# Routed-expert rows gathered together with their attention base from a second DRAM table, replacing the late base gathers and some accumulating scatters

A Trainium2 kernel in raw Bass, reviewed for correctness before it was run.

## The reference

~~~python
import numpy as np
import jax
import jax.numpy as jnp
def _softmax(x, axis=-1):
    return jax.nn.softmax(x, axis=axis)
def _gelu(x):
    return jax.nn.gelu(x, approximate=True)
def _silu(x):
    return jax.nn.silu(x)
def _sigmoid(x):
    return jax.nn.sigmoid(x)
def _layernorm(x, axis=-1, eps=1e-05):
    m = jnp.mean(x, axis=axis, keepdims=True)
    v = jnp.var(x, axis=axis, keepdims=True)
    return (x - m) / jnp.sqrt(v + eps)
def _scatter_add(tgt, idx, src, axis=0):
    return tgt.at[idx].add(src)
def _segment_sum(src, seg, n):
    return jax.ops.segment_sum(src, seg, n)
kernel_name = 'mk_prb_d1_jaxref_r8_f8fe02'
def setup_inputs(seed: int=0):
    np.random.seed(seed)
    _w = jnp.asarray
    def _L0_attn_setup():
        import jax, jax.numpy as jnp
        import numpy as np
        B, N, D = (2, 1024, 128)
        H = 16
        HD = D // H
        EPS = 1e-06
        def _feature_map(a):
            return jax.nn.elu(a) + 1.0
        key = jax.random.key(seed)
        ks = jax.random.split(key, 5)
        scale = 1.0 / np.sqrt(D)
        return {'x': jax.random.normal(ks[0], (B, N, D), dtype=jnp.float32), 'Wq': jax.random.normal(ks[1], (D, D), dtype=jnp.float32) * scale, 'Wk': jax.random.normal(ks[2], (D, D), dtype=jnp.float32) * scale, 'Wv': jax.random.normal(ks[3], (D, D), dtype=jnp.float32) * scale, 'Wo': jax.random.normal(ks[4], (D, D), dtype=jnp.float32) * scale}
    _L0_attn_in = _L0_attn_setup()
    def _L0_ffn_setup():
        import jax, jax.numpy as jnp
        import numpy as np
        E, D, F = (8, 128, 512)
        B, S = (4, 256)
        def _layernorm(x, g, b, eps=1e-05):
            mu = jnp.mean(x, axis=-1, keepdims=True)
            var = jnp.var(x, axis=-1, keepdims=True)
            return (x - mu) * jax.lax.rsqrt(var + eps) * g + b
        key = jax.random.key(seed)
        ks = jax.random.split(key, 5)
        return {'input_features': jax.random.normal(ks[0], (B, S, D), jnp.float32), 'centroids': jax.random.normal(ks[1], (E, D), jnp.float32) * 0.1, 'ln_g': jnp.ones((E, D), jnp.float32), 'ln_b': jnp.zeros((E, D), jnp.float32), 'w1': jax.random.normal(ks[2], (E, F, D), jnp.float32) * (1.0 / np.sqrt(D).astype(np.float32)), 'b1': jnp.zeros((E, F), jnp.float32), 'w2': jax.random.normal(ks[3], (E, D, F), jnp.float32) * (1.0 / np.sqrt(F).astype(np.float32)), 'b2': jnp.zeros((E, D), jnp.float32)}
    _L0_ffn_in = _L0_ffn_setup()
    _d = {'L0_attn_x': _L0_attn_in['x'], 'L0_attn_Wq': _L0_attn_in['Wq'], 'L0_attn_Wk': _L0_attn_in['Wk'], 'L0_attn_Wv': _L0_attn_in['Wv'], 'L0_attn_Wo': _L0_attn_in['Wo'], 'L0_ffn_centroids': _L0_ffn_in['centroids'], 'L0_ffn_ln_g': _L0_ffn_in['ln_g'], 'L0_ffn_ln_b': _L0_ffn_in['ln_b'], 'L0_ffn_w1': _L0_ffn_in['w1'], 'L0_ffn_b1': _L0_ffn_in['b1'], 'L0_ffn_w2': _L0_ffn_in['w2'], 'L0_ffn_b2': _L0_ffn_in['b2']}
    _x0 = _d['L0_attn_x']
    _d['L0_attn_x'] = jax.random.normal(jax.random.fold_in(jax.random.key(seed), 1), (16, 256, 128), dtype=_x0.dtype)
    del _x0
    return _d
def reference(L0_attn_x, L0_attn_Wq, L0_attn_Wk, L0_attn_Wv, L0_attn_Wo, L0_ffn_centroids, L0_ffn_ln_g, L0_ffn_ln_b, L0_ffn_w1, L0_ffn_b1, L0_ffn_w2, L0_ffn_b2):
    def _L0_attn_ref(x, Wq, Wk, Wv, Wo):
        import jax, jax.numpy as jnp
        import numpy as np
        B, N, D = (2, 1024, 128)
        H = 16
        HD = D // H
        EPS = 1e-06
        def _feature_map(a):
            return jax.nn.elu(a) + 1.0
        b, n, d = x.shape
        q = _feature_map((x @ Wq.T).reshape(b, n, H, HD))
        k = _feature_map((x @ Wk.T).reshape(b, n, H, HD))
        v = (x @ Wv.T).reshape(b, n, H, HD)
        kv = jnp.einsum('bnhd,bnhm->bhdm', k, v)
        k_sum = k.sum(axis=1)
        numerator = jnp.einsum('bnhd,bhdm->bnhm', q, kv)
        denominator = jnp.einsum('bnhd,bhd->bnh', q, k_sum)[..., None]
        out = numerator / (denominator + EPS)
        out = out.reshape(b, n, d)
        return out @ Wo.T
    def _L0_ffn_ref(input_features, centroids, ln_g, ln_b, w1, b1, w2, b2):
        import jax, jax.numpy as jnp
        import numpy as np
        E, D, F = (8, 128, 512)
        B, S = (4, 256)
        def _layernorm(x, g, b, eps=1e-05):
            mu = jnp.mean(x, axis=-1, keepdims=True)
            var = jnp.var(x, axis=-1, keepdims=True)
            return (x - mu) * jax.lax.rsqrt(var + eps) * g + b
        Bf, Sf, Df = input_features.shape
        x = input_features.reshape(-1, Df)
        aff = x @ centroids.T
        assign = jnp.argmax(aff, axis=1)
        order = jnp.argsort(assign)
        xs = x[order]
        es = assign[order]
        alpha = jax.nn.sigmoid(jnp.take_along_axis(aff[order], es[:, None], axis=1))
        nE = centroids.shape[0]
        y = jnp.zeros_like(xs)
        for e in range(nE):
            h = _layernorm(xs, ln_g[e], ln_b[e])
            h = jax.nn.relu(h @ w1[e].T + b1[e])
            ye = xs + h @ w2[e].T + b2[e]
            y = y + jnp.where((es == e)[:, None], ye, 0.0)
        out_sorted = alpha * y + (1.0 - alpha) * xs
        inv = jnp.argsort(order)
        return out_sorted[inv].reshape(Bf, Sf, Df)
    x = L0_attn_x
    xn = _layernorm(x, axis=-1)
    x = x + _L0_attn_ref(xn, L0_attn_Wq, L0_attn_Wk, L0_attn_Wv, L0_attn_Wo) + _L0_ffn_ref(xn, L0_ffn_centroids, L0_ffn_ln_g, L0_ffn_ln_b, L0_ffn_w1, L0_ffn_b1, L0_ffn_w2, L0_ffn_b2)
    return x
_drawn_inputs = setup_inputs
def setup_inputs(seed=0):
    import zlib
    import numpy as np
    out = dict(_drawn_inputs(seed))
    spreads = {'L0_ffn_ln_g': (1.0, 0.2),
     'L0_ffn_ln_b': (0.0, 0.276),
     'L0_ffn_b1': (0.0, 0.284),
     'L0_ffn_b2': (0.0, 0.1)}
    factors = {'L0_attn_Wq': 7.135, 'L0_attn_Wk': 3.773}
    for name, (base, spread) in spreads.items():
        noise = np.random.default_rng([zlib.crc32(name.encode()), seed]).standard_normal(out[name].shape)
        drawn = base * np.exp(spread * noise) if base else spread * noise
        out[name] = jnp.asarray(drawn.astype(out[name].dtype))
    for name, factor in factors.items():
        out[name] = (out[name] * factor).astype(out[name].dtype)
    return out
~~~

## The kernel before

This version passed the check below.

Parts that the change does not touch are left out, as marked.

~~~python
import concourse.bass as bass
from concourse import mybir
from contextlib import ExitStack
def linear_attention_and_routed_experts(
    nc, x_dram, wq_dram, wk_dram, wv_dram, wo_dram, cent_dram, g_dram, b_dram, w1_dram, b1_dram, w2_dram, b2_dram, out_dram,
):
    f32, bf16, f16, i32 = mybir.dt.float32, mybir.dt.bfloat16, mybir.dt.float16, mybir.dt.int32
    ALU = mybir.AluOpType
    ACT = mybir.ActivationFunctionType
    AX = mybir.AxisListType
    P = 128
    NB, NS, D = x_dram.shape
    NTOK = NB * NS
    NT = NTOK // P
    TB = NS // P
    _, FC, E = b1_dram.shape
    F = FC * P
    H = 16
    HD = D // H
    KVW = D + H
    NSTEP = NT + E - 1
    ZW = D + 4
    AT_C, AT_ALPHA = D, D + 1
    EPS_LN, EPS_ATT = 1e-5, 1e-6
    CHUNK = (0, 8, 20, 32)
    NCH = len(CHUNK) - 1
    TC = 12
    X_FIRST = 4
    TG = 4
    XN_ACT = (3, 2, 1)
    CHOOSE = (0, 16, 28, 32)
    STORES = 4
    NG = NT // TG
    LAG = 1
    V_BANKS = 3
    K_BANKS = 4
    TOKENS_AT = 10
    KV_PER_BANK = 3
    AHEAD = 4
    W1_RING = 8
    PARTS = 4
    TH = NT // PARTS
    PER_WORD = 3
    TURN = 3
    LOOK = 3
    ZT_RING = 3
    FFN_AT = NB
    G_TWO = (2, 5, 8, 11, 14)
    S_TWO = (3, 6)
    LATE = 3
    LATE_AT = 14
    PIECES = 8
    TP = NT // PIECES
    TO_TILES = 1.5 * P * 2.0 ** 23
    WORDS = NSTEP // PER_WORD
    assert D == P and TB == 2 and NSTEP == WORDS * PER_WORD and 8 * NT <= 256 and E == 8
    x_t = x_dram.rearrange("b (p j) d -> p b j d", p=P)
    out_t = out_dram.rearrange("b (p j) d -> p b j d", p=P)
    z_dram = nc.dram_tensor("z_rows", (NTOK, ZW), f32, kind="Internal").ap()
    z_t = z_dram.rearrange("(b p j) d -> p b j d", p=P, j=TB)
    out_rows = out_dram.rearrange("b n d -> (b n) d")
    ctx = ExitStack()
    with ctx:
        def sb(name, shape, dt=f32):
            return ctx.enter_context(nc.sbuf_tensor(name, shape, dt))
        def sem(name):
            return ctx.enter_context(nc.semaphore(name))
        bank = [ctx.enter_context(nc.psum_tensor(f"bank{i}", [P, 512], f32)) for i in range(8)]
        RANKS, TOKENS, KV = 7, 7, (5, 6, 4, 5, 6, 4)
        ZT, HT = 0, 5
        wq, wk, wo = (sb(n, [P, D]) for n in ("wq", "wk", "wo"))
        cent_wv = sb("cent_wv", [P, E + D])
        ln_g, ln_b = sb("ln_g", [P, E]), sb("ln_b", [P, E])
# ... lines 74 to 82 left out
        tile_start = sb("tile_start", [P, NT, NT], f16)
        start_row = sb("start_row", [P, NT], bf16)
        token_no = sb("token_no", [P, NT])
        token_half = sb("token_half", [P, NT], f16)
        rank_e = sb("rank_e", [P, E, NT])
        ones_f = sb("ones_f", [P, E * NT])
        reach = sb("reach", [P, NSTEP, E - 1])
        step_8 = sb("step_8", [1, NSTEP])
        step_pos = sb("step_pos", [P, NSTEP])
        place_in_word = sb("place_in_word", [1, PER_WORD])
        x = sb("x", [P, NT, D])
        xn = sb("xn", [P, NT, ZW])
        rows = sb("rows", [P, NT, ZW])
        xnT = sb("xnT", [P, NT * P])
        stats = sb("stats", [P, NT, 6])
        ms_a, ms_b = sb("ms_a", [P, 3, TC]), sb("ms_b", [P, 2, TC])
        mean = sb("mean", [P, NT])
        var_e = sb("var_e", [P, 2, NT])
        std = sb("std", [P, 2, NT])
        nw_a, nw_b = sb("nw_a", [P, 2, TC]), sb("nw_b", [P, 2, TC])
        rinv = sb("rinv", [P, 2, TC])
        rstd = sb("rstd", [P, 2, NT])
        shift = sb("shift", [P, NT])
        spread = sb("spread", [P, NT])
        warm = sb("warm", [P, 1])
# ... lines 108 to 119 left out
        tile_val = sb("tile_val", [P, NT, NT], f16)
        token_at = sb("token_at", [P, NT], i32)
        starts = sb("starts", [P, E - 1])
        past = sb("past", [P, NSTEP, E - 1])
        ex_f, row_pos, row_ex, own = (sb(n, [P, NSTEP]) for n in ("ex_f", "row_pos", "row_ex", "own"))
        code = sb("code", [1, NSTEP])
        code_p = sb("code_p", [1, NSTEP])
        word_f, word = sb("word_f", [1, WORDS]), sb("word", [1, WORDS], i32)
        v_all = sb("v_all", [P, NT, E + KVW])
        feat_k = sb("feat_k", [P, NT, D])
        w1_now = feat_k
        kv_all = sb("kv_all", [P, NB, KVW])
        k_neg, k_exp = sb("k_neg", [P, 2, TB * P]), sb("k_exp", [P, K_BANKS, TB * P])
        q_neg, q_exp = k_neg, k_exp
        feat_q = sb("feat_q", [P, 2, TB * P])
        den, rden = sb("den", [P, TB, H]), sb("rden", [P, TB, H])
        heads = sb("heads", [P, 2, TB, D])
        headsT = sb("headsT", [P, 2, TB * P])
        base_late = sb("base_late", [P, LATE, D])
        scaled = sb("scaled", [P, TURN, D])
        rowsT = xn
        zT = sb("zT", [P, ZT_RING, P])
        hT = sb("hT", [P, 2, F])
        weight = sb("weight", [P, 2, 1])
        y_own = sb("y_own", [P, 2, D])
        x_first_in = sem("x_first_in")
        x_in = [sem(f"x_in{c}") for c in range(NCH)]
        cent_wv_in, small_in, bias_in, attw_in, w2_in = (sem(n) for n in ("cent_wv_in", "small_in", "bias_in", "attw_in", "w2_in"))
        w1_in = [sem(f"w1_in{i}") for i in range(W1_RING)]
        z_out = sem("z_out")
        gather_in = [sem(f"gather_in{i}") for i in range(AHEAD)]
        base_in = [sem(f"base_in{i}") for i in range(LATE)]
        late_ready = sem("late_ready")
        base_out = sem("base_out")
        y_out = sem("y_out")
        const_step, const_ready, ident_ready = sem("const_step"), sem("const_ready"), sem("ident_ready")
        aug_ready, rows_ready, lane_full, starts_full = (
            sem(n) for n in ("aug_ready", "rows_ready", "lane_full", "starts_full"))
        stat_done, chain, var_ready, std_ready = sem("stat_done"), sem("chain"), sem("var_ready"), sem("std_ready")
        xn_by_dve, xn_by_act, rstd_ready = sem("xn_by_dve"), sem("xn_by_act"), sem("rstd_ready")
        xt_done, xnT_ready = sem("xt_done"), sem("xnT_ready")
        route, max_ready, sig_exp, chosen_ready, meta_ready = (
            sem(n) for n in ("route", "max_ready", "sig_exp", "chosen_ready", "meta_ready"))
        ranks_done, tok_done, index_ready, expert_ready = (sem(n) for n in ("ranks_done", "tok_done", "index_ready", "expert_ready"))
        lane_ready, tile_val_ready, own_ready = sem("lane_ready"), sem("tile_val_ready"), sem("own_ready")
        v_done, v_copied = sem("v_done"), sem("v_copied")
        k_done, k_neg_ready, k_exp_ready, k_summed, kv_done, kv_ready = (
            sem(n) for n in ("k_done", "k_neg_ready", "k_exp_ready", "k_summed", "kv_done", "kv_ready"))
        q_done, q_neg_ready, q_exp_ready, q_ready = (sem(n) for n in ("q_done", "q_neg_ready", "q_exp_ready", "q_ready"))
        num_done, den_ready, rden_ready, heads_ready = (sem(n) for n in ("num_done", "den_ready", "rden_ready", "heads_ready"))
        ht_done, ht_copied, att_done, base_ready = (sem(n) for n in ("ht_done", "ht_copied", "att_done", "base_ready"))
        scaled_ready = sem("scaled_ready")
        turn_done, rowsT_ready, zt_ready, h_done, h_ready, y_done, y_own_ready, weight_ready, y_ready = (
            sem(n) for n in ("turn_done", "rowsT_ready", "zt_ready", "h_done", "h_ready", "y_done", "y_own_ready", "weight_ready", "y_ready"))
        block = ctx.enter_context(nc.Block(no_gpsimd_drain=True))
        def chunk_of(t):
# ... lines 176 to 183 left out
        def q_bank(b):
            return bank[1 if b % 2 else 3]
        def num_bank(b):
            return bank[4 if b % 2 else 7]
        def out_bank(b):
            return bank[{NB - 3: 1, NB - 2: 4, NB - 1: 1}.get(b, 2 if b % 2 else 6)]
        def w1_place(s):
            return w1_now[:, s % W1_RING * FC:(s % W1_RING + 1) * FC, :]
        def one(v, i):
            return v[:, bass.ds(i, 1), 0:D].rearrange("p a d -> p (a d)")
        class Steps:
            def __init__(self, eng):
# ... lines 196 to 201 left out
            def expert(self, s):
                v, at = self.word(s)
                return (v >> at) & 7 if at else v & 7
            def tile(self, s):
                v, at = self.word(s)
                return (v >> (at + 3)) & 31
        @block.sync
        def _(sp):
            def load_x(first_t, last_t):
                pairs = slice(first_t // TB, last_t // TB)
                return sp.dma_start(x[:, first_t:last_t, :].rearrange("p (b j) d -> p b j d", j=TB), x_t[:, pairs, :, :])
            load_x(0, X_FIRST).then_inc(x_first_in, 16)
            for c in range(NCH):
                load_x(X_FIRST if c == 0 else CHUNK[c], CHUNK[c + 1]).then_inc(x_in[c], 16)
            sp.dma_start(cent_wv[:, 0:E], cent_dram).then_inc(cent_wv_in, 16)
            sp.dma_start(cent_wv[:, E:E + D], wv_dram).then_inc(cent_wv_in, 16)
            for dst, src in ((wk, wk_dram), (wq, wq_dram), (wo, wo_dram)):
                sp.dma_start(dst[:, :], src).then_inc(attw_in, 16)
            for dst, src in ((ln_g, g_dram), (ln_b, b_dram)):
                sp.dma_start(dst[:, :], src).then_inc(small_in, 16)
            sp.dma_start(b1[:, :, :], b1_dram).then_inc(bias_in, 16)
            sp.dma_start(b2[:, :], b2_dram.rearrange("e d -> (e d)").partition_broadcast(P)).then_inc(bias_in, 16)
            sp.dma_start(w2[:, :], w2_dram).then_inc(w2_in, 16)
            sp.wait_ge(aug_ready, 2)
            sp.wait_ge(meta_ready, 2)
            sp.wait_ge(xn_by_act, NG)
            sp.wait_ge(xn_by_dve, NG)
            for c in range(STORES):
                pairs = slice(c * NB // STORES, (c + 1) * NB // STORES)
                part = slice(c * NT // STORES, (c + 1) * NT // STORES)
                sp.dma_start(z_t[:, pairs, :, :], xn[:, part, :].rearrange("p (b j) d -> p b j d", j=TB)).then_inc(z_out, 16)
            def fetch_w1(s):
                e = steps.expert(s)
                wait_for(sp, h_done, s - W1_RING + 1)
                sp.dma_start(w1_place(s).rearrange("p c d -> p (c d)"), w1_dram[:, bass.ds(e * F, F)]).then_inc(w1_in[s % W1_RING], 16)
            def store_base(c):
                part = slice(c * TP, (c + 1) * TP)
                sp.wait_ge(base_ready, (c + 1) * TP // TB)
                sp.dma_start(out_t[:, c * TP // TB:(c + 1) * TP // TB, :, :],
                             x[:, part, :].rearrange("p (b j) d -> p b j d", j=TB)).then_inc(base_out, 16)
            sp.wait_ge(expert_ready, 1)
            sp.wait_ge(kv_done, NB)
            steps = Steps(sp)
            for s in range(W1_RING):
                fetch_w1(s)
            for c in range(PIECES):
                store_base(c)
            for s in range(W1_RING, NSTEP):
                fetch_w1(s)
            sp.wait_ge(base_out, 16 * PIECES)
            sp.wait_ge(y_out, 16 * NT)
        @block.gpsimd
        def _(pool):
# ... lines 255 to 260 left out
            g.memset(before[:, :], 1.0).then_inc(const_step, 1)
            pool.wait_ge(const_step, 3)
            g.affine_select(out=ident[:, :], in_=ident[:, :], compare_op=ALU.not_equal, fill=1.0, base=0,
                            pattern=[[-1, P]], channel_multiplier=1).then_inc(ident_ready, 1)
            for col, shape in ((head_mask[:, 0:D], [0, HD]), (head_mask[:, D:KVW], [0, 1])):
                pat = [[-HD, H], shape]
                v = col.rearrange("p (h j) -> p h j", h=H)
                g.affine_select(out=v, in_=v, compare_op=ALU.is_ge, fill=0.0, base=0,
                                pattern=pat, channel_multiplier=1).then_inc(const_step, 1)
            pool.wait_ge(const_step, 5)
            for col, shape in ((head_mask[:, 0:D], [0, HD]), (head_mask[:, D:KVW], [0, 1])):
                v = col.rearrange("p (h j) -> p h j", h=H)
# ... lines 273 to 278 left out
            g.memset(ones_f[:, :], 1.0).then_inc(const_ready, 1)
            g.memset(upto[:, 0:1], 0.0).then_inc(const_ready, 1)
            g.iota(token_no[:, :], pattern=[[NS, NB], [1, TB]], base=-(NTOK // 2), channel_multiplier=TB, **fine).then_inc(const_ready, 1)
            g.iota(reach[:, :, :], pattern=[[P, NSTEP], [-P, E - 1]], base=0, channel_multiplier=0, **fine).then_inc(const_ready, 1)
            g.iota(step_8[:, :], pattern=[[8, NSTEP]], base=0, channel_multiplier=0, **fine).then_inc(const_ready, 1)
            g.iota(step_pos[:, :], pattern=[[P, NSTEP]], base=0, channel_multiplier=1, **fine).then_inc(const_ready, 1)
            for j in range(PER_WORD):
                g.memset(place_in_word[:, j:j + 1], float(256 ** j)).then_inc(const_ready, 1)
            g.memset(v_all[:, :, E + D:E + KVW], 1.0).then_inc(aug_ready, 1)
            g.memset(xn[:, :, AT_ALPHA + 1:ZW], 0.0).then_inc(aug_ready, 1)
            def gather(t):
                wait_for(pool, gather_in[t % AHEAD], 16 * (t // AHEAD))
                g.indirect_dma_start(
                    out=rows[:, t, :], out_offset=None, in_=z_dram,
                    in_offset=bass.IndirectOffsetOnAxis(ap=token_at[:, t:t + 1], axis=0),
                ).then_inc(gather_in[t % AHEAD], 16)
            def gather_base(i):
                g.indirect_dma_start(
                    out=base_late[:, i, :], out_offset=None, in_=out_rows,
                    in_offset=bass.IndirectOffsetOnAxis(ap=token_at[:, NT - LATE + i:NT - LATE + i + 1], axis=0),
                ).then_inc(base_in[i], 16)
            def scatter_added(t):
                pool.wait_ge(y_ready, min(t + E, NSTEP))
                g.indirect_dma_start(
                    out=out_rows, out_offset=bass.IndirectOffsetOnAxis(ap=token_at[:, t:t + 1], axis=0),
                    in_=rows[:, t, 0:D], in_offset=None, compute_op=ALU.add,
                ).then_inc(y_out, 16)
            def scatter_whole(t):
                pool.wait_ge(y_ready, min(t + E, NSTEP))
                g.indirect_dma_start(
                    out=out_rows, out_offset=bass.IndirectOffsetOnAxis(ap=token_at[:, t:t + 1], axis=0),
                    in_=rows[:, t, 0:D], in_offset=None,
                ).then_inc(y_out, 16)
            for b in range(NB):
                pool.wait_ge(k_exp_ready, b + 1)
                two = feat_k[:, TB * b:TB * (b + 1), :].rearrange("p j d -> p (j d)")
                g.tensor_tensor(two, two, k_exp[:, b % K_BANKS, :], ALU.add).then_inc(k_summed, 1)
            pool.wait_ge(z_out, 16 * STORES)
            pool.wait_ge(index_ready, 1)
            gather(0)
            gathers = iter(range(1, NT))
            for b in range(NB):
                pool.wait_ge(q_done, b + 1)
                gather(next(gathers))
                if b in G_TWO:
                    pool.wait_ge(num_done, b)
                    gather(next(gathers))
            for s in range(E):
                pool.wait_ge(h_done, s + 1)
                gather(next(gathers))
                if s in S_TWO:
                    pool.wait_ge(turn_done, s + LOOK + 2)
                    gather(next(gathers))
            pool.wait_ge(base_out, 16 * PIECES)
            for t in range(NT - LATE):
                scatter_added(t)
                if 0 <= t - LATE_AT < LATE:
                    gather_base(t - LATE_AT)
            for t in range(NT - LATE, NT):
                scatter_whole(t)
        @block.scalar
        def _(act):
            a = nc.scalar
            def sqrt_of(c):
                part = slice(CHUNK[c], CHUNK[c + 1])
                act.wait_ge(var_ready, c + 1)
                a.activation(std[:, :, part], var_e[:, :, part], ACT.Sqrt).then_inc(std_ready, 1)
            def copy_xnT(gr):
                act.wait_ge(xt_done, gr + 1)
                a.activation(xnT[:, gr * TG * P:(gr + 1) * TG * P], bank[gr % 2][:, :], ACT.Copy).then_inc(xnT_ready, 1)
            def normalise(gr):
                act.wait_ge(rstd_ready, chunk_of(gr * TG) + 1)
                for t in range(gr * TG, gr * TG + XN_ACT[chunk_of(gr * TG)]):
                    last = a.activation(xn[:, t, 0:D], x[:, t, :], ACT.Identity, bias=shift[:, t:t + 1], scale=rstd[:, 0, t:t + 1])
                last.then_inc(xn_by_act, 1)
            def expand_lanes():
                act.wait_ge(rows_ready, 1)
                a.activation(lane_neg[:, :, :], lane_row[:, :].unsqueeze(2).to_broadcast([P, P, NT]), ACT.Copy).then_inc(lane_full, 1)
            def copy_v(b):
                act.wait_ge(v_done, b + 1)
                a.activation(v_all[:, TB * b:TB * (b + 1), 0:E + D],
                             bank[2 + b % V_BANKS][:, 0:TB * (E + D)].rearrange("p (j d) -> p j d", j=TB), ACT.Copy).then_inc(v_copied, 1)
            act.wait_ge(rows_ready, 1)
            a.activation(warm[:, :], lane_row[:, 0:1], ACT.Sqrt)
            expand_lanes()
# ... lines 364 to 373 left out
            for gr in range(2, NG + LAG):
# ... lines 375 to 381 left out
                for j in range(TG // TB):
                    copy_v((gr - LAG) * TG // TB + j)
            act.wait_ge(max_ready, len(CHOOSE) - 1)
            a.activation(alpha_e[:, :], aff_max[:, :], ACT.Exp, scale=-1.0).then_inc(sig_exp, 1)
            def exp_of_k(b):
                part, neg = b % K_BANKS, b % 2
                act.wait_ge(k_done, b + 1)
                wait_for(act, k_summed, b - K_BANKS + 1)
                a.activation(k_neg[:, neg, :], bank[part][:, 0:TB * P], ACT.Relu, scale=-1.0).then_inc(k_neg_ready, 1)
                a.activation(feat_k[:, TB * b:TB * (b + 1), :].rearrange("p j d -> p (j d)"), bank[part][:, 0:TB * P], ACT.Relu)
                act.wait_ge(k_neg_ready, b + 1)
                a.activation(k_exp[:, part, :], k_neg[:, neg, :], ACT.Exp, scale=-1.0).then_inc(k_exp_ready, 1)
            for b in range(NB):
                exp_of_k(b)
            def exp_of_q(b, par):
                act.wait_ge(q_done, b + 1)
                wait_for(act, q_ready, b - 1)
                a.activation(q_neg[:, par, :], q_bank(b)[:, 0:TB * P], ACT.Relu, scale=-1.0).then_inc(q_neg_ready, 1)
                act.wait_ge(q_neg_ready, b + 1)
                a.activation(q_exp[:, par, :], q_neg[:, par, :], ACT.Exp, scale=-1.0).then_inc(q_exp_ready, 1)
            def copy_headsT(b, par):
                act.wait_ge(ht_done, b + 1)
                a.activation(headsT[:, par, :], bank[HT][:, 0:TB * P], ACT.Copy).then_inc(ht_copied, 1)
            def hidden(s, par, e):
                act.wait_ge(h_done, s + 1)
                for c in range(FC):
                    last = a.activation(hT[:, par, c * P:(c + 1) * P], bank[hidden_bank(s)][:, c * P:(c + 1) * P], ACT.Relu,
                                        bias=b1[:, c, bass.ds(e, 1)])
                last.then_inc(h_ready, 1)
            def copy_rowsT(t):
                act.wait_ge(turn_done, t + 1)
                a.activation(rowsT[:, t, 0:D], bank[ZT][:, 0:P], ACT.Copy).then_inc(rowsT_ready, 1)
            act.wait_ge(k_summed, NB - 2)
            act.wait_ge(bias_in, 16 * 2)
            act.wait_ge(expert_ready, 1)
            steps = Steps(act)
            steps.word(0)
            for j in range(FFN_AT + NSTEP):
                s = j - FFN_AT
                if j < NB:
                    exp_of_q(j, j % 2)
                if 0 <= s + LOOK < NT:
                    copy_rowsT(s + LOOK)
                if s >= 0:
                    hidden(s, s % 2, steps.expert(s))
# ... lines 427 to 431 left out
        def _(pe):
            t_ = nc.tensor
            pe.wait_ge(ident_ready, 1)
            def transpose_x(gr):
# ... lines 436 to 438 left out
                for j in range(TG):
                    last = t_.transpose(bank[gr % 2][:, j * P:(j + 1) * P], xn[:, gr * TG + j, 0:D], ident[:, :])
                last.then_inc(xt_done, 1)
            def values(b):
# ... lines 443 to 493 left out
            def num(b, par):
# ... lines 495 to 499 left out
                for j in range(TB):
                    mm = t_.matmul(num_bank(b)[:, j * KVW:(j + 1) * KVW], feat_q[:, par, j * P:(j + 1) * P], kv_all[:, b, :],
                                   start=True, stop=True)
                mm.then_inc(num_done, 1)
            def turn_heads(b, par):
                pe.wait_ge(heads_ready, b + 1)
# ... lines 506 to 518 left out
            def turn_rows(t):
                pe.wait_ge(scaled_ready, t + 1)
                wait_for(pe, rowsT_ready, t)
                t_.transpose(bank[ZT][:, 0:P], scaled[:, t % TURN, :], ident[:, :]).then_inc(turn_done, 1)
            def hidden(s, par):
                pe.wait_ge(zt_ready, s + 1)
# ... lines 525 to 527 left out
                for c in range(FC):
                    last = t_.matmul(bank[hidden_bank(s)][:, c * P:(c + 1) * P], w1_now[:, s % W1_RING * FC + c, :], zT[:, s % ZT_RING, :],
                                     start=True, stop=True)
                last.then_inc(h_done, 1)
            def second(s, par, e):
                pe.wait_ge(h_ready, s + 1)
# ... lines 534 to 538 left out
                for c in range(FC):
                    last = t_.matmul(bank[y_bank(s)][:, 0:D], hT[:, par, c * P:(c + 1) * P],
                                     w2[:, bass.ds(e * (FC * D) + c * D, D)], start=(c == 0), stop=(c == FC - 1))
                last.then_inc(y_done, 1)
            pe.wait_ge(attw_in, 16 * 3)
# ... lines 544 to 560 left out
            for j in range(1, FFN_AT + NSTEP + 1):
                s = j - FFN_AT
                if j < NB:
                    project_q(j)
                if 0 <= s + LOOK < NT:
                    turn_rows(s + LOOK)
                if j - 1 < NB:
                    num(j - 1, (j - 1) % 2)
# ... lines 569 to 577 left out
        def _(dve):
            v_ = nc.vector
            def statistics(c):
                if c < NCH:
                    dve.wait_ge(x_in[c] if c else x_first_in, 16)
                    for t in range(CHUNK[c], CHUNK[c + 1]):
                        if t == X_FIRST:
# ... lines 585 to 595 left out
            def moments(c, filling):
# ... lines 597 to 607 left out
                v_.tensor_scalar(var_e[:, 0, part], var, 1.0, EPS_LN, ALU.mult, ALU.add)
                v_.tensor_scalar(var_e[:, 1, part], var, 1.0 + EPS_LN, EPS_LN * EPS_LN, ALU.mult, ALU.add).then_inc(var_ready, 1)
            def rsqrts(c, filling):
                part = slice(CHUNK[c], CHUNK[c + 1])
# ... lines 612 to 620 left out
            def normalise(c):
                for t in range(CHUNK[c], CHUNK[c + 1]):
                    if t % TG >= XN_ACT[c]:
                        ins = v_.tensor_scalar(xn[:, t, 0:D], x[:, t, :], mean[:, t:t + 1], rstd[:, 0, t:t + 1], ALU.subtract, ALU.mult)
                        if t % TG == TG - 1:
                            ins.then_inc(xn_by_dve, 1)
# ... lines 627 to 646 left out
            def second_norm():
                v_.tensor_tensor(spread[:, :], var_e[:, 0, :], rstd[:, 0, :], ALU.mult).then_inc(chain, 1)
                dve.wait_ge(chain, chained[0] + 1)
                v_.tensor_tensor(xn[:, :, AT_C], spread[:, :], rstd[:, 1, :], ALU.mult).then_inc(meta_ready, 1)
            steps_done = [0]
            def then(ins):
# ... lines 653 to 673 left out
            def weights():
                dve.wait_ge(sig_exp, 1)
                then(v_.tensor_scalar(alpha_1[:, :], alpha_e[:, :], 1.0, None, ALU.add))
                v_.reciprocal(xn[:, :, AT_ALPHA:AT_ALPHA + 1], alpha_1[:, :].unsqueeze(2)).then_inc(meta_ready, 1)
            def positions():
                dve.wait_ge(ranks_done, 1)
                total_p = bank[RANKS][:, E * NT:2 * E * NT]
                then(v_.tensor_tensor_scan(upto[:, 1:], ones_f[:, :], total_p, 0.0, ALU.mult, ALU.add))
                then(v_.tensor_tensor(rt_b[:, :, :], ahead, rank_p, ALU.add))
                then(v_.tensor_tensor(rt_a[:, :, :], rt_b[:, :, :], chosen[:, :, :], ALU.mult))
                then(v_.tensor_reduce(pos[:, :], rt_a[:, :, :].rearrange("p e t -> p t e"), AX.X, ALU.add))
                then(v_.tensor_scalar(pos_up[:, :], pos[:, :], -(P - 1) / 2.0, TO_TILES, ALU.add, ALU.add))
                v_.tensor_scalar(hi[:, :], pos_up[:, :], -TO_TILES, None, ALU.add)
                then(v_.scalar_tensor_tensor(lo_neg[:, :], pos_up[:, :], -TO_TILES, pos[:, :], ALU.add, ALU.subtract))
            def hot_tiles():
                dve.wait_ge(starts_full, 2)
# ... lines 690 to 697 left out
            def slot_tokens():
                dve.wait_ge(tok_done, 1)
                v_.tensor_scalar(token_at[:, :], bank[TOKENS][:, 0:NT], float(NTOK // 2), None, ALU.add).then_inc(index_ready, 1)
            def staircase():
                dve.wait_ge(const_ready, 14)
                then(v_.tensor_scalar(starts[:, :], upto[:, NT:(E - 1) * NT + 1:NT], float(NTOK - 1), None, ALU.min))
                then(v_.tensor_tensor(past[:, :, :], reach[:, :, :], starts[:, :].unsqueeze(1).to_broadcast([P, NSTEP, E - 1]), ALU.is_gt))
                v_.tensor_reduce(ex_f[:, :], past[:, :, :], AX.X, ALU.add).then_inc(own_ready, 1)
            def words():
                dve.wait_ge(own_ready, 1)
                then(v_.scalar_tensor_tensor(code[:, :], ex_f[0:1, :], -7.0, step_8[:, :], ALU.mult, ALU.add))
                then(v_.tensor_tensor(code_p[:, :].rearrange("p (w j) -> p w j", j=PER_WORD),
                                      code[:, :].rearrange("p (w j) -> p w j", j=PER_WORD),
                                      place_in_word[:, :].unsqueeze(1).to_broadcast([1, WORDS, PER_WORD]), ALU.mult))
                then(v_.tensor_reduce(word_f[:, :], code_p[:, :].rearrange("p (w j) -> p w j", j=PER_WORD), AX.X, ALU.add))
                v_.tensor_copy(word[:, :], word_f[:, :]).then_inc(expert_ready, 1)
            def owners():
                then(v_.scalar_tensor_tensor(row_pos[:, :], ex_f[:, :], -float(P), step_pos[:, :], ALU.mult, ALU.add))
                then(v_.tensor_tensor(past[:, :, :], row_pos[:, :].unsqueeze(2).to_broadcast([P, NSTEP, E - 1]),
                                      upto[:, NT:(E - 1) * NT + 1:NT].unsqueeze(1).to_broadcast([P, NSTEP, E - 1]), ALU.is_ge))
                then(v_.tensor_reduce(row_ex[:, :], past[:, :, :], AX.X, ALU.add))
                v_.tensor_tensor(own[:, :], row_ex[:, :], ex_f[:, :], ALU.is_equal).then_inc(own_ready, 1)
            for c in range(len(CHOOSE) - 2):
# ... lines 721 to 728 left out
            def mask_kv(g):
                some = slice(g * KV_PER_BANK, min((g + 1) * KV_PER_BANK, NB))
                n = some.stop - some.start
                dve.wait_ge(kv_done, some.stop)
# ... lines 733 to 748 left out
            def scale(t):
                dve.wait_ge(gather_in[t % AHEAD], 16 * (t // AHEAD + 1))
                wait_for(dve, turn_done, t - TURN + 1)
                v_.tensor_scalar(scaled[:, t % TURN, :], rows[:, t, 0:D], rows[:, t, AT_C:AT_C + 1], None, ALU.mult).then_inc(scaled_ready, 1)
            def features_q(b, par):
                dve.wait_ge(q_exp_ready, b + 1)
                wait_for(dve, num_done, b - 1)
                v_.scalar_tensor_tensor(feat_q[:, par, :], q_bank(b)[:, 0:TB * P], 0.0, q_exp[:, par, :], ALU.max, ALU.add)\
                  .then_inc(q_ready, 1)
            def divide(b, par, between):
                dve.wait_ge(num_done, b + 1)
                nd = num_bank(b)[:, 0:TB * KVW].rearrange("p (j c) -> p j c", j=TB)
                v_.tensor_scalar(den[:, :, :], nd[:, :, D:KVW], EPS_ATT, None, ALU.add).then_inc(den_ready, 1)
                between()
                dve.wait_ge(den_ready, b + 1)
# ... lines 764 to 769 left out
            def add_attention(b):
                dve.wait_ge(att_done, b + 1)
                two = x[:, b * TB:(b + 1) * TB, :]
                v_.tensor_tensor(two, out_bank(b)[:, 0:TB * D].rearrange("p (j d) -> p j d", j=TB), two, ALU.add).then_inc(base_ready, 1)
            def turned(s, e, tile):
                dve.wait_ge(rowsT_ready, min(s + 1, NT))
                wait_for(dve, h_done, s - ZT_RING + 1)
                v_.tensor_scalar(zT[:, s % ZT_RING, :], one(rowsT, tile), ln_g[:, bass.ds(e, 1)], ln_b[:, bass.ds(e, 1)],
                                 ALU.mult, ALU.add).then_inc(zt_ready, 1)
            def result(s, par, e, tile):
                dve.wait_ge(y_done, s + 1)
                v_.tensor_tensor(weight[:, par, :], own[:, s:s + 1], rows[:, bass.ds(tile, 1), AT_ALPHA:AT_ALPHA + 1].rearrange("p a d -> p (a d)"),
                                 ALU.mult).then_inc(weight_ready, 1)
                v_.tensor_tensor(y_own[:, par, :], bank[y_bank(s)][:, 0:D], b2[:, bass.ds(e * D, D)], ALU.add).then_inc(y_own_ready, 1)
            def accumulate(s, par, tile):
                dve.wait_ge(weight_ready, s + 1)
                dve.wait_ge(y_own_ready, s + 1)
                wait_for(dve, y_ready, s)
                if s >= NT - LATE:
                    dve.wait_ge(late_ready, LATE)
                v_.scalar_tensor_tensor(one(rows, tile), y_own[:, par, :], weight[:, par, :], one(rows, tile), ALU.mult, ALU.add)\
                  .then_inc(y_ready, 1)
            def nothing_between():
                pass
            def attention(j):
                q = (lambda: features_q(j, j % 2)) if j < NB else nothing_between
                if 0 <= j - 1 < NB:
                    divide(j - 1, (j - 1) % 2, q)
                else:
                    q()
            def add_base(i):
                t = NT - LATE + i
                dve.wait_ge(base_in[i], 16)
                v_.tensor_tensor(rows[:, t, 0:D], rows[:, t, 0:D], base_late[:, i, :], ALU.add).then_inc(late_ready, 1)
            dve.wait_ge(small_in, 16 * 2)
            dve.wait_ge(bias_in, 16 * 2)
            dve.wait_ge(own_ready, 2)
            steps = Steps(dve)
            steps.word(0)
            for j in range(FFN_AT + NSTEP + 2):
                s = j - FFN_AT
                if s >= 2:
                    result(s - 2, s % 2, steps.expert(s - 2), steps.tile(s - 2))
                if -2 <= s < 0:
                    turned(s + 2, steps.expert(s + 2), steps.tile(s + 2))
                attention(j)
                if s >= 2:
                    accumulate(s - 2, s % 2, steps.tile(s - 2))
                if 2 <= s + 2 < NSTEP:
                    turned(s + 2, steps.expert(s + 2), steps.tile(s + 2))
                if 0 <= s + LOOK + 2 < NT:
                    scale(s + LOOK + 2)
                if 0 <= j - 3 < NB:
                    add_attention(j - 3)
                if s == NT - LATE:
                    for i in range(LATE):
                        add_base(i)
                if 0 <= s + 3 < NSTEP:
                    steps.word(s + 3)
def kernel(L0_attn_x, L0_attn_Wq, L0_attn_Wk, L0_attn_Wv, L0_attn_Wo, L0_ffn_centroids, L0_ffn_ln_g, L0_ffn_ln_b,
           L0_ffn_w1, L0_ffn_b1, L0_ffn_w2, L0_ffn_b2):
    import numpy as np
    import concourse.bacc as bacc
    from concourse.bass_utils import run_bass_kernel_spmd
    P = 128
    x = np.ascontiguousarray(L0_attn_x)
    w1, b1, w2 = (np.asarray(v) for v in (L0_ffn_w1, L0_ffn_b1, L0_ffn_w2))
    E, F, D = w1.shape
    C = F // P
# ... lines 839 to 850 left out
    for name, a in laid.items():
        a = np.ascontiguousarray(a)
        arrays["in_" + name] = a
        args.append(nc.dram_tensor("in_" + name, a.shape, mybir.dt.from_np(a.dtype), kind="ExternalInput").ap())
    args.append(nc.dram_tensor("out", x.shape, mybir.dt.from_np(x.dtype), kind="ExternalOutput").ap())
# ... lines 856 to 859 left out
~~~

## The change

The kernel keeps a second DRAM table, `zb_dram`, whose rows hold the normalised token row and, once attention has finished, its residual-plus-attention base. Tiles from `EARLY` = 17 on are gathered from it, so `add_base` forms the sum in SBUF and the tile leaves with a plain scatter instead of an accumulating one. The first 17 tiles keep the old table and the accumulating scatter, because their gathers must start before the base exists. Gathers are re-paced to one per query block, then one per expert step, and the last few are interleaved with the scatters.

~~~diff
--- before.py
+++ after.py
@@ -19,8 +19,9 @@
     HD = D // H
     KVW = D + H
     NSTEP = NT + E - 1
     ZW = D + 4
+    ZB = ZW + D
     AT_C, AT_ALPHA = D, D + 1
     EPS_LN, EPS_ATT = 1e-5, 1e-6
     CHUNK = (0, 8, 20, 32)
     NCH = len(CHUNK) - 1
@@ -44,12 +45,10 @@
     TURN = 3
     LOOK = 3
     ZT_RING = 3
     FFN_AT = NB
-    G_TWO = (2, 5, 8, 11, 14)
-    S_TWO = (3, 6)
-    LATE = 3
-    LATE_AT = 14
+    EARLY = NB + 1
+    G_STEPS = E
     PIECES = 8
     TP = NT // PIECES
     TO_TILES = 1.5 * P * 2.0 ** 23
     WORDS = NSTEP // PER_WORD
@@ -57,8 +56,10 @@
     x_t = x_dram.rearrange("b (p j) d -> p b j d", p=P)
     out_t = out_dram.rearrange("b (p j) d -> p b j d", p=P)
     z_dram = nc.dram_tensor("z_rows", (NTOK, ZW), f32, kind="Internal").ap()
     z_t = z_dram.rearrange("(b p j) d -> p b j d", p=P, j=TB)
+    zb_dram = nc.dram_tensor("z_base_rows", (NTOK, ZB), f32, kind="Internal").ap()
+    zb_t = zb_dram.rearrange("(b p j) d -> p b j d", p=P, j=TB)
     out_rows = out_dram.rearrange("b n d -> (b n) d")
     ctx = ExitStack()
     with ctx:
         def sb(name, shape, dt=f32):
@@ -91,9 +92,9 @@
         step_pos = sb("step_pos", [P, NSTEP])
         place_in_word = sb("place_in_word", [1, PER_WORD])
         x = sb("x", [P, NT, D])
         xn = sb("xn", [P, NT, ZW])
-        rows = sb("rows", [P, NT, ZW])
+        rows = sb("rows", [P, NT, ZB])
         xnT = sb("xnT", [P, NT * P])
         stats = sb("stats", [P, NT, 6])
         ms_a, ms_b = sb("ms_a", [P, 3, TC]), sb("ms_b", [P, 2, TC])
         mean = sb("mean", [P, NT])
@@ -134,9 +135,8 @@
         feat_q = sb("feat_q", [P, 2, TB * P])
         den, rden = sb("den", [P, TB, H]), sb("rden", [P, TB, H])
         heads = sb("heads", [P, 2, TB, D])
         headsT = sb("headsT", [P, 2, TB * P])
-        base_late = sb("base_late", [P, LATE, D])
         scaled = sb("scaled", [P, TURN, D])
         rowsT = xn
         zT = sb("zT", [P, ZT_RING, P])
         hT = sb("hT", [P, 2, F])
@@ -147,11 +147,10 @@
         cent_wv_in, small_in, bias_in, attw_in, w2_in = (sem(n) for n in ("cent_wv_in", "small_in", "bias_in", "attw_in", "w2_in"))
         w1_in = [sem(f"w1_in{i}") for i in range(W1_RING)]
         z_out = sem("z_out")
         gather_in = [sem(f"gather_in{i}") for i in range(AHEAD)]
-        base_in = [sem(f"base_in{i}") for i in range(LATE)]
         late_ready = sem("late_ready")
-        base_out = sem("base_out")
+        base_out, zb_out = sem("base_out"), sem("zb_out")
         y_out = sem("y_out")
         const_step, const_ready, ident_ready = sem("const_step"), sem("const_ready"), sem("ident_ready")
         aug_ready, rows_ready, lane_full, starts_full = (
             sem(n) for n in ("aug_ready", "rows_ready", "lane_full", "starts_full"))
@@ -229,8 +228,12 @@
             for c in range(STORES):
                 pairs = slice(c * NB // STORES, (c + 1) * NB // STORES)
                 part = slice(c * NT // STORES, (c + 1) * NT // STORES)
                 sp.dma_start(z_t[:, pairs, :, :], xn[:, part, :].rearrange("p (b j) d -> p b j d", j=TB)).then_inc(z_out, 16)
+            for j in range(TB):
+                for c in range(STORES):
+                    sp.dma_start(zb_t[:, c * NB // STORES:(c + 1) * NB // STORES, j, 0:ZW],
+                                 xn[:, c * NT // STORES + j:(c + 1) * NT // STORES:TB, :]).then_inc(zb_out, 16)
             def fetch_w1(s):
                 e = steps.expert(s)
                 wait_for(sp, h_done, s - W1_RING + 1)
                 sp.dma_start(w1_place(s).rearrange("p c d -> p (c d)"), w1_dram[:, bass.ds(e * F, F)]).then_inc(w1_in[s % W1_RING], 16)
@@ -238,8 +241,11 @@
                 part = slice(c * TP, (c + 1) * TP)
                 sp.wait_ge(base_ready, (c + 1) * TP // TB)
                 sp.dma_start(out_t[:, c * TP // TB:(c + 1) * TP // TB, :, :],
                              x[:, part, :].rearrange("p (b j) d -> p b j d", j=TB)).then_inc(base_out, 16)
+                for j in range(TB):
+                    sp.dma_start(zb_t[:, c * TP // TB:(c + 1) * TP // TB, j, ZW:ZB],
+                                 x[:, c * TP + j:(c + 1) * TP:TB, :]).then_inc(zb_out, 16)
             sp.wait_ge(expert_ready, 1)
             sp.wait_ge(kv_done, NB)
             steps = Steps(sp)
             for s in range(W1_RING):
@@ -287,17 +293,13 @@
             g.memset(v_all[:, :, E + D:E + KVW], 1.0).then_inc(aug_ready, 1)
             g.memset(xn[:, :, AT_ALPHA + 1:ZW], 0.0).then_inc(aug_ready, 1)
             def gather(t):
                 wait_for(pool, gather_in[t % AHEAD], 16 * (t // AHEAD))
+                table, width = (z_dram, ZW) if t < EARLY else (zb_dram, ZB)
                 g.indirect_dma_start(
-                    out=rows[:, t, :], out_offset=None, in_=z_dram,
+                    out=rows[:, t, 0:width], out_offset=None, in_=table,
                     in_offset=bass.IndirectOffsetOnAxis(ap=token_at[:, t:t + 1], axis=0),
                 ).then_inc(gather_in[t % AHEAD], 16)
-            def gather_base(i):
-                g.indirect_dma_start(
-                    out=base_late[:, i, :], out_offset=None, in_=out_rows,
-                    in_offset=bass.IndirectOffsetOnAxis(ap=token_at[:, NT - LATE + i:NT - LATE + i + 1], axis=0),
-                ).then_inc(base_in[i], 16)
             def scatter_added(t):
                 pool.wait_ge(y_ready, min(t + E, NSTEP))
                 g.indirect_dma_start(
                     out=out_rows, out_offset=bass.IndirectOffsetOnAxis(ap=token_at[:, t:t + 1], axis=0),
@@ -319,24 +321,22 @@
             gathers = iter(range(1, NT))
             for b in range(NB):
                 pool.wait_ge(q_done, b + 1)
                 gather(next(gathers))
-                if b in G_TWO:
-                    pool.wait_ge(num_done, b)
-                    gather(next(gathers))
-            for s in range(E):
+            pool.wait_ge(zb_out, 16 * TB * (STORES + PIECES))
+            for s in range(G_STEPS):
                 pool.wait_ge(h_done, s + 1)
                 gather(next(gathers))
-                if s in S_TWO:
-                    pool.wait_ge(turn_done, s + LOOK + 2)
-                    gather(next(gathers))
             pool.wait_ge(base_out, 16 * PIECES)
-            for t in range(NT - LATE):
-                scatter_added(t)
-                if 0 <= t - LATE_AT < LATE:
-                    gather_base(t - LATE_AT)
-            for t in range(NT - LATE, NT):
-                scatter_whole(t)
+            for t in range(NT):
+                if t < EARLY:
+                    scatter_added(t)
+                else:
+                    scatter_whole(t)
+                for t in gathers:
+                    pool.wait_ge(h_done, t - EARLY + 1)
+                    gather(t)
+                    break
         @block.scalar
         def _(act):
             a = nc.scalar
             def sqrt_of(c):
@@ -408,8 +408,10 @@
                     last = a.activation(hT[:, par, c * P:(c + 1) * P], bank[hidden_bank(s)][:, c * P:(c + 1) * P], ACT.Relu,
                                         bias=b1[:, c, bass.ds(e, 1)])
                 last.then_inc(h_ready, 1)
             def copy_rowsT(t):
+                if t == 0:
+                    act.wait_ge(zb_out, 16 * STORES * TB)
                 act.wait_ge(turn_done, t + 1)
                 a.activation(rowsT[:, t, 0:D], bank[ZT][:, 0:P], ACT.Copy).then_inc(rowsT_ready, 1)
             act.wait_ge(k_summed, NB - 2)
             act.wait_ge(bias_in, 16 * 2)
@@ -784,10 +786,10 @@
             def accumulate(s, par, tile):
                 dve.wait_ge(weight_ready, s + 1)
                 dve.wait_ge(y_own_ready, s + 1)
                 wait_for(dve, y_ready, s)
-                if s >= NT - LATE:
-                    dve.wait_ge(late_ready, LATE)
+                if s >= EARLY:
+                    dve.wait_ge(late_ready, min(s, NT - 1) - EARLY + 1)
                 v_.scalar_tensor_tensor(one(rows, tile), y_own[:, par, :], weight[:, par, :], one(rows, tile), ALU.mult, ALU.add)\
                   .then_inc(y_ready, 1)
             def nothing_between():
                 pass
@@ -796,12 +798,10 @@
                 if 0 <= j - 1 < NB:
                     divide(j - 1, (j - 1) % 2, q)
                 else:
                     q()
-            def add_base(i):
-                t = NT - LATE + i
-                dve.wait_ge(base_in[i], 16)
-                v_.tensor_tensor(rows[:, t, 0:D], rows[:, t, 0:D], base_late[:, i, :], ALU.add).then_inc(late_ready, 1)
+            def add_base(t):
+                v_.tensor_tensor(rows[:, t, 0:D], rows[:, t, 0:D], rows[:, t, ZW:ZB], ALU.add).then_inc(late_ready, 1)
             dve.wait_ge(small_in, 16 * 2)
             dve.wait_ge(bias_in, 16 * 2)
             dve.wait_ge(own_ready, 2)
             steps = Steps(dve)
@@ -818,13 +818,12 @@
                 if 2 <= s + 2 < NSTEP:
                     turned(s + 2, steps.expert(s + 2), steps.tile(s + 2))
                 if 0 <= s + LOOK + 2 < NT:
                     scale(s + LOOK + 2)
+                    if s + LOOK + 2 >= EARLY:
+                        add_base(s + LOOK + 2)
                 if 0 <= j - 3 < NB:
                     add_attention(j - 3)
-                if s == NT - LATE:
-                    for i in range(LATE):
-                        add_base(i)
                 if 0 <= s + 3 < NSTEP:
                     steps.word(s + 3)
 def kernel(L0_attn_x, L0_attn_Wq, L0_attn_Wk, L0_attn_Wv, L0_attn_Wo, L0_ffn_centroids, L0_ffn_ln_g, L0_ffn_ln_b,
            L0_ffn_w1, L0_ffn_b1, L0_ffn_w2, L0_ffn_b2):
~~~

## The check

The check is the build for the chip, then a run in the instruction-level simulator with its race detector on. The run must end, and the outputs must be finite and agree with the reference within bounds. The ways it can end:

A. it passes
B. a data race: two accesses to the same memory (SBUF, PSUM or DRAM) that nothing orders, a PSUM bank conflict among them
C. a semaphore race: a wait that different increments can meet, or an increment or clear that is not ordered with a wait and can change what the wait sees
D. deadlock or hang: instructions wait on each other for ever, whether the build finds the cycle, the simulator stops, or the run times out
E. NaN or inf turns up in an output or on the way
F. wrong values: finite, but they differ from the reference by more than the check allows
G. a read of memory that was never written or still holds another tile's data, or an access out of bounds
H. the build refuses the kernel: no space, an operand or instruction that the hardware rules do not allow, or a check of the builder such as low-precision accumulation
I. the chip stops the program with an error

## The review, before the run

**`zb_out` (least trusted).** Two groups of SP DMAs increment it. The row stores give TB*STORES = 8 DMAs, or 128. Each `store_base(c)` adds two more, so eight pieces give 16 DMAs, or 256. The total is 384.

Pool waits for `16 * TB * (STORES + PIECES)` = 384. That is the full total, so only all 24 DMAs can meet it.

ACT waits for a part: `act.wait_ge(zb_out, 16 * STORES * TB)` = 128, before `copy_rowsT(0)` overwrites `xn` through `rowsT = xn`. It is meant to mean "the eight row stores have finished reading xn". This holds only if no base store can increment before them.

`copy_rowsT(0)` runs at s = -3, so j = 13. `store_base(0)` needs only `base_ready` 2, which `add_attention(1)` gives at j = 4. By j = 13 several pieces can be in flight. Before `store_base`, SP waits for `expert_ready`, `kv_done` and `base_ready`; none of them depends on the row stores completing. Seven row stores plus one base store, or a mix of partial increments, also reach 128.

The Trainium skill, "DMA: Bandwidth & Descriptors", says that completion is not FIFO per issuing engine. It also says that DMAs in flight on one semaphore can fill each other's count. Sharing the SP queue therefore closes nothing.

The chain through `turn_done`, `scaled_ready`, `gather_in` and `z_out` protects the old `z_t` stores, not the `zb_t` stores. This partial wait is thus the only guard on ACT's write. The visible older code avoids the pattern: `x_in[c]`, `w1_in[i]` and `gather_in[i]` are separate semaphores, and `z_out`, `base_out` and `attw_in` are waited at their totals. If the checker does not report the wait itself, the `xn` read and write are unordered.

**Deadlock.** Gathers 0..16 follow the waits for `z_out` and `index_ready`, and gathers 1..16 also wait for `q_done` 1..16. The 384 wait needs `add_attention(15)` at s = 2, when DVE has reached only `scale(7)`. Gathers 17..24 wait for `h_done` 1..8. Gather 25+i follows scatter i, which needs `y_ready` i+8, reached at s = i+9. `scale(25+i)` comes at s = 20+i. No cycle. `gathers` holds 31 items: 16 + 8 + 7.

**`gather_in`.** Gather 17 waits for slot 1 at 64, which is gathers 1, 5, 9 and 13. Safe.

**`late_ready`.** A step's tile never exceeds its step number. `accumulate(s)` waits for `min(s, NT - 1) - EARLY + 1`, which covers `add_base` of that tile. It runs in trip s+2, after `add_base` up to s+6. The maximum is 15, against 15 increments. The increments come from one in-order engine, so partial counts are sound here.

**`rows`.** `add_base(t)` directly follows `scale(t)`, which reads the same columns. This is a write after read in program order on one engine, with no wait between them. It is probably accepted. The gather is covered by the wait in `scale`. `scatter_whole` is covered by `y_ready`.

**Layout.** `xn[:, c*8+j:(c+1)*8:2, :]` gives four tiles against four pairs. The base slice gives two against two. Columns 0:132 and 132:260 are disjoint and all written, so there is no uninitialised read.

**Output.** Plain scatters follow `base_out` 128, so they replace the base already stored there. The sum is xn + weight*y + base, as before. The order of the additions changes for tiles 17 to 28.

**SBUF.** `rows` grows by 16,384 bytes per partition and `base_late` returns 1,536. With the hidden buffers estimated, the total is roughly 207 KB against about 213 KB usable. It is tight but probably fits.

**PSUM.** Untouched.

Chances: A 20%, B 10%, C 57%, D 2%, E 0.5%, F 2%, G 1%, H 7%, I 0.5%.

Forecast: C

## The result

The version failed with a semaphore race.

~~~text
SemaphoreRace: Activation (I-1221) waits for semaphore $124 zb_out >= 128, which can be met by SP (I-74) (incremented it to 16), SP (I-75) (incremented it to 32), SP (I-76) (incremented it to 48), SP (I-77) (incremented it to 64), SP (I-78) (incremented it to 80), SP (I-79) (incremented it to 96), SP (I-80) (incremented it to 112), SP (I-81) (incremented it to 128) and also by SP (I-179) (incremented it to 144), SP (I-180) (incremented it to 160), SP (I-183) (incremented it to 176), SP (I-184) (incremented it to 192), SP (I-187) (incremented it to 208), SP (I-188) (incremented it to 224), SP (I-191) (incremented it to 240), SP (I-192) (incremented it to 256): on hardware the wait may pass after either.
~~~

## The repair

A later version passed the same check. Against the failing version:

~~~diff
--- before.py
+++ after.py
@@ -143,19 +143,19 @@
         weight = sb("weight", [P, 2, 1])
         y_own = sb("y_own", [P, 2, D])
         x_first_in = sem("x_first_in")
         x_in = [sem(f"x_in{c}") for c in range(NCH)]
         cent_wv_in, small_in, bias_in, attw_in, w2_in = (sem(n) for n in ("cent_wv_in", "small_in", "bias_in", "attw_in", "w2_in"))
         w1_in = [sem(f"w1_in{i}") for i in range(W1_RING)]
         z_out = sem("z_out")
         gather_in = [sem(f"gather_in{i}") for i in range(AHEAD)]
         late_ready = sem("late_ready")
-        base_out, zb_out = sem("base_out"), sem("zb_out")
+        base_out, zb_out, zx_out = sem("base_out"), sem("zb_out"), sem("zx_out")
         y_out = sem("y_out")
         const_step, const_ready, ident_ready = sem("const_step"), sem("const_ready"), sem("ident_ready")
         aug_ready, rows_ready, lane_full, starts_full = (
             sem(n) for n in ("aug_ready", "rows_ready", "lane_full", "starts_full"))
         stat_done, chain, var_ready, std_ready = sem("stat_done"), sem("chain"), sem("var_ready"), sem("std_ready")
         xn_by_dve, xn_by_act, rstd_ready = sem("xn_by_dve"), sem("xn_by_act"), sem("rstd_ready")
         xt_done, xnT_ready = sem("xt_done"), sem("xnT_ready")
         route, max_ready, sig_exp, chosen_ready, meta_ready = (
             sem(n) for n in ("route", "max_ready", "sig_exp", "chosen_ready", "meta_ready"))
@@ -226,19 +226,19 @@
             sp.wait_ge(xn_by_act, NG)
             sp.wait_ge(xn_by_dve, NG)
             for c in range(STORES):
                 pairs = slice(c * NB // STORES, (c + 1) * NB // STORES)
                 part = slice(c * NT // STORES, (c + 1) * NT // STORES)
                 sp.dma_start(z_t[:, pairs, :, :], xn[:, part, :].rearrange("p (b j) d -> p b j d", j=TB)).then_inc(z_out, 16)
             for j in range(TB):
                 for c in range(STORES):
                     sp.dma_start(zb_t[:, c * NB // STORES:(c + 1) * NB // STORES, j, 0:ZW],
-                                 xn[:, c * NT // STORES + j:(c + 1) * NT // STORES:TB, :]).then_inc(zb_out, 16)
+                                 xn[:, c * NT // STORES + j:(c + 1) * NT // STORES:TB, :]).then_inc(zx_out, 16)
             def fetch_w1(s):
                 e = steps.expert(s)
                 wait_for(sp, h_done, s - W1_RING + 1)
                 sp.dma_start(w1_place(s).rearrange("p c d -> p (c d)"), w1_dram[:, bass.ds(e * F, F)]).then_inc(w1_in[s % W1_RING], 16)
             def store_base(c):
                 part = slice(c * TP, (c + 1) * TP)
                 sp.wait_ge(base_ready, (c + 1) * TP // TB)
                 sp.dma_start(out_t[:, c * TP // TB:(c + 1) * TP // TB, :, :],
                              x[:, part, :].rearrange("p (b j) d -> p b j d", j=TB)).then_inc(base_out, 16)
@@ -316,19 +316,20 @@
                 two = feat_k[:, TB * b:TB * (b + 1), :].rearrange("p j d -> p (j d)")
                 g.tensor_tensor(two, two, k_exp[:, b % K_BANKS, :], ALU.add).then_inc(k_summed, 1)
             pool.wait_ge(z_out, 16 * STORES)
             pool.wait_ge(index_ready, 1)
             gather(0)
             gathers = iter(range(1, NT))
             for b in range(NB):
                 pool.wait_ge(q_done, b + 1)
                 gather(next(gathers))
-            pool.wait_ge(zb_out, 16 * TB * (STORES + PIECES))
+            pool.wait_ge(zx_out, 16 * TB * STORES)
+            pool.wait_ge(zb_out, 16 * TB * PIECES)
             for s in range(G_STEPS):
                 pool.wait_ge(h_done, s + 1)
                 gather(next(gathers))
             pool.wait_ge(base_out, 16 * PIECES)
             for t in range(NT):
                 if t < EARLY:
                     scatter_added(t)
                 else:
                     scatter_whole(t)
@@ -404,19 +405,19 @@
                 a.activation(headsT[:, par, :], bank[HT][:, 0:TB * P], ACT.Copy).then_inc(ht_copied, 1)
             def hidden(s, par, e):
                 act.wait_ge(h_done, s + 1)
                 for c in range(FC):
                     last = a.activation(hT[:, par, c * P:(c + 1) * P], bank[hidden_bank(s)][:, c * P:(c + 1) * P], ACT.Relu,
                                         bias=b1[:, c, bass.ds(e, 1)])
                 last.then_inc(h_ready, 1)
             def copy_rowsT(t):
                 if t == 0:
-                    act.wait_ge(zb_out, 16 * STORES * TB)
+                    act.wait_ge(zx_out, 16 * STORES * TB)
                 act.wait_ge(turn_done, t + 1)
                 a.activation(rowsT[:, t, 0:D], bank[ZT][:, 0:P], ACT.Copy).then_inc(rowsT_ready, 1)
             act.wait_ge(k_summed, NB - 2)
             act.wait_ge(bias_in, 16 * 2)
             act.wait_ge(expert_ready, 1)
             steps = Steps(act)
             steps.word(0)
             for j in range(FFN_AT + NSTEP):
                 s = j - FFN_AT
~~~

## Which parts matter

Each of these was run through the same check:

- only the part of the repair at lines 152 to 152 (from `base_out, zb_out = sem("base_out"), sem("zb_out")`) of the failing version: failed with a semaphore race, as before
- the repair without its part at lines 235 to 235 (from `xn[:, c * NT // STORES + j:(c + 1) * NT // STORES:TB, :]).then_inc(zb_`) of the failing version: deadlocked ("DeadlockException: Deadlock detected! / simulate(): machine quiescent with 7 timeline(s) still parked — deadlock: /   core 0 I-1222: parked on SemWait { wait: SyncWait { sync_type: semaphore, id: 125, ant_name: Some("zx_out"), wait_mode: sem_ge_imm, wait_value: Some(128), wait_reg: None }, receive_overhead_ns: 4 }")
- the repair without its part at lines 325 to 325 (from `pool.wait_ge(zb_out, 16 * TB * (STORES + PIECES))`) of the failing version: deadlocked ("DeadlockException: Deadlock detected! / simulate(): machine quiescent with 6 timeline(s) still parked — deadlock: /   core 0 I-1736: parked on SemWait { wait: SyncWait { sync_type: semaphore, id: 176, ant_name: Some("turn_done"), wait_mode: sem_ge_imm, wait_value: Some(18), wait_reg: None }, receive_overhead_ns: 8 }")
- the repair without its part at lines 413 to 413 (from `act.wait_ge(zb_out, 16 * STORES * TB)`) of the failing version: failed with a semaphore race ("SemaphoreRace: SP (I-195) increments semaphore 124:zb_out from 128 to 144 and is not ordered after Activation (I-1222)'s wait for it >= 128, which can be met by SP (I-179) (incremented it to 16), SP (I-180) (incremented it to 32), SP (I-183) (incremented it to 48), SP (I-184) (incremented it to 64), SP (I-187) (incremented it to 80), SP (I-188) (incremented it to 96), SP (I-191) (incremented it to 112), SP (I-192) (incremented it to 128) and also by SP (I-180) (incremented it to 32), SP (I-183) (incremented it to 48), SP (I-184) (incremented it to 64), S")

## Why

**The lines.** Two groups of SP DMAs increment one semaphore. The row stores read `xn` and end in `xn[:, c * NT // STORES + j:(c + 1) * NT // STORES:TB, :]).then_inc(zb_out, 16)`. With `TB` = 2 and `STORES` = 4 that is eight DMAs, worth 128. In `store_base`, each of the eight pieces adds two DMAs ending in `x[:, c * TP + j:(c + 1) * TP:TB, :]).then_inc(zb_out, 16)`. That is sixteen DMAs, worth 256. The total is 384.

ACT waits for a part of that total, `act.wait_ge(zb_out, 16 * STORES * TB)`, which is 128. It sits before `copy_rowsT(0)` writes `rowsT`, another name for `xn`. The wait is meant to say that the row stores have finished reading `xn`.

**How the message arises.** `copy_rowsT(0)` is in ACT's trip j = 13. Before it, `exp_of_q(13, 1)` calls `wait_for(act, q_ready, b - 1)` with 12. `features_q(11)` gives that increment in DVE trip 11, after `add_attention(7)` in trip 10. So `base_ready` is at least 8, and pieces 0 to 3 may be stored. Those are eight base DMAs, worth 128 by themselves.

SP reaches them through `expert_ready`, `kv_done` and `base_ready`. No visible wait there needs a row store to have completed. The tool names I-74 to I-81 as one way to meet the wait. It names eight later SP increments, in pairs from I-179 and I-180 to I-191 and I-192, as another. The pairing matches four pieces of two DMAs.

**The repair.** The row stores get their own semaphore, `zx_out`, whose total is 128. ACT waits for that total, so only all eight row stores can meet the wait. `zb_out` keeps the base stores, total 256, and Pool waits for 128 on one and 256 on the other. This is a cure: the wait now proves that the eight row stores have finished reading `xn`. Pool's old wait for 384 was sound; it changed only because the counts moved.

**The parts.**
- Declaring `zx_out` alone leaves the same race.
- Without the change to the row stores, nothing increments `zx_out`, and an instruction parks on `zx_out` for 128.
- Without Pool's change, Pool asks `zb_out` for 384 when it can reach only 256. Gathers 0 to 16 come before that wait and gather 17 after it. So `scale(17)` and `turn_rows(17)` never run. The parked wait for `turn_done` 18 matches `copy_rowsT(17)`.
- Without ACT's change, ACT waits for 128 out of the 256 from base stores alone, and the checker reports a race again.

All three changed uses are therefore needed.

Raising ACT's wait to 384 would not serve (not run). The last base store needs `add_attention(15)`, which needs `exp_of_q(15)`, and ACT runs that two trips after the wait.

**Not settled.** The list may stop at 256 because eight base stores suffice or because no more had run; the message does not say which.

## On a chip

Yes in principle: the Trainium skill, "DMA: Bandwidth & Descriptors", says that DMAs in flight on one semaphore can fill each other's count and that completion is not FIFO per issuing engine, so ACT could overwrite `xn` while a row store still reads it and spoil rows of `zb_dram`. The row stores are issued long before the first base store can be, so the window looks small. No run shown is on a chip, so how often it would happen is unknown.

## The review in hindsight

The forecast was right, and for the tool's reason. The deciding step was to split the total by producer, 128 from the row stores and 256 from the base stores. The review then asked what stops a base store from incrementing before the row stores complete: "none of them depends on the row stores completing". It also saw that `z_out` protects the old stores but not the new ones, so the partial wait was the only guard.

Its example was "Seven row stores plus one base store". The tool's list holds a stronger case: its eight base stores are worth 128 with no row store at all. The review left it at "several pieces can be in flight"; following `q_ready` 12 back to `add_attention(7)` would have shown that four pieces are already released by then.

The worries about SBUF space and about `add_base` directly after `scale` are closed as far as this check goes by the repaired version, which passes with both unchanged.

## What to carry to other kernels

When DMAs for two purposes increment one semaphore, add up the total and compare every wait with it. A wait for less than the total does not show which DMAs have landed if DMAs beyond the intended ones can be in flight before the intended ones have landed, even when one engine issues them all in the wanted order. Give each group that is waited for alone its own semaphore and wait for its full count. When counts move to a new semaphore, change every waiter with them: the runs with one use left behind deadlocked or raced again.
